# A change to a kernel

A Trainium2 kernel in raw Bass. Each change is traced through the code before it is run; then its result is given, and at the end why.

## The inputs

From the reference program:

~~~python
kernel_name = 'mk_flamingo_gated_d1_seqx_r8_3b58e6'
~~~

The reference program's inputs, by name, type and shape:

~~~text
x: float32 [8, 128, 512]
ctx_4096: float32 [8, 128, 512]
mask_BxSxS2_bk0: bool [8, 128, 128]
g_xattn: float32 [1]
g_ffn: float32 [1]
L0_xattn_position_bias: float32 [32, 128, 128]
L0_xattn_ln_weight: float32 [512]
L0_xattn_w_q: float32 [4096, 512]
L0_xattn_w_k: float32 [4096, 512]
L0_xattn_w_v: float32 [4096, 512]
L0_xattn_w_out: float32 [512, 4096]
L0_ffn_base_W: float32 [512, 512]
L0_ffn_gate_W: float32 [28, 512]
L0_ffn_lora_A: float32 [28, 8, 512]
L0_ffn_lora_B: float32 [28, 512, 8]
~~~

## The kernel

This version passes the check below. Parts that the changes do not touch are left out, as marked.

~~~python
from contextlib import ExitStack
import concourse.bass as bass
from concourse import mybir
F32 = mybir.dt.float32
F32R = mybir.dt.float32r
U8 = mybir.dt.uint8
U32 = mybir.dt.uint32
ALU = mybir.AluOpType
ACT = mybir.ActivationFunctionType
AX = mybir.AxisListType
P = 128
B, S, D = 8, 128, 512
H, DH = 32, 128
# ... lines 14 to 17 left out
T = B * S
C = D // P
HP = 2
NPH = H // HP
HALF = T // 2
UNITS = HP * 2
BU = B // 2
VC = B // 2
PROJ0 = 2 * UNITS + VC
PROJ = UNITS + VC
BANKS = 4
WQ, WK, WV, WO = range(4)
# ... lines 30 to 32 left out
ERH = ER // 2
G = B // 2
WARM = 9
LG = 256
NQ = NPH - 1
PRODUCTS = 7
POSTS = 5
# ... lines 40 to 42 left out
def build(nc, x, ctx_t, weights, bias, mask, g_x, g_f, ln_w, out):
    ctx = ExitStack()
    with ctx:
# ... lines 46 to 55 left out
        qt, kt = sb("qt", [P, HP, T]), sb("kt", [P, HP, T])
# ... lines 57 to 59 left out
        bias_sb = sb("bias_sb", [P, HP, S])
        comb = sb("comb", [P, HP, B, S])
        mask_u8 = sb("mask_u8", [P, B, S], U8)
        mask_add = sb("mask_add", [P, B, S])
        row_any = sb("row_any", [P, B])
        attn = sb("attn", [P, C * T])
        neg_max, row_sum, row_scale = (sb(n, [P, UNITS, BU]) for n in ("neg_max", "row_sum", "row_scale"))
# ... lines 67 to 80 left out
        score_ps = [bank(f"score_ps{i}") for i in range(2)]
        turn_ps, pv_ps = bank("turn_ps"), bank("pv_ps")
        proj_ps = [bank(f"proj_ps{i}") for i in range(BANKS)]
        q_spill = nc.dram_tensor("q_spill", (NPH, P, HP, T), F32, kind="Internal").ap()
        probs = attn[:, 0:UNITS * BU * S].rearrange("p (n b s) -> p n b s", n=UNITS, b=BU)
        probs_t = attn[:, UNITS * BU * S:].rearrange("p (t j b s) -> p t j b s", t=2, j=HP, b=BU)
# ... lines 87 to 100 left out
        ctx_raw = [t[:, i, :] for t in (qt, kt) for i in range(HP)]
        xn = comb[:, :, :, :].rearrange("p h (a b) s -> p (h a) (b s)", b=D // S)
        xf = v_sb[:, :, :].rearrange("p (i n) d -> p i (n d)", n=2)
        result = attn[:, 0:UNITS * D].rearrange("p (n d) -> p n d", n=UNITS)
        x_again = [w_raw[:, i // 2, (i % 2) * D:(i % 2 + 1) * D] for i in range(6)] + [qt[:, 0, i * D:(i + 1) * D] for i in range(2)]
        base_w = [w[:, 0:2, :].rearrange("p a (c n) -> p (a c) n", n=D) for w in (w_hi, w_lo)]
        lg_w = [w[:, 2, :].rearrange("p (c n) -> p c n", n=LG) for w in (w_hi, w_lo)]
        lb_w = [w[0:ERH, 3, :].rearrange("p (e n) -> p e n", n=D) for w in (w_hi, w_lo)]
        xn_ps = [score_ps[0], score_ps[1], turn_ps, pv_ps]
        at_last = (ct_hi, ct_lo)
# ... lines 111 to 119 stand in the diff
        def half(t):
            return slice(t * HALF, (t + 1) * HALF)
        def lg_ps(i):
            return (turn_ps, pv_ps)[i % G // 2][:, (i % 2) * LG:(i % 2 + 1) * LG]
        hgt_ps = proj_ps[3][0:ERH, :].rearrange("p (i e s) -> p i e s", i=2, e=2)
# ... lines 125 to 132 left out
        q_prod, q_copied, q_post, q_in = sem("q_prod"), sem("q_copied"), sem("q_post"), sem("q_in")
        q_stored = {k: sem(f"q_stored{k[0]}{k[1]}") for k in ((0, 0), (0, 1), (1, 0), (1, 1))}
        bias_in, mask_in, small_in = sem("bias_in"), sem("mask_in"), sem("small_in")
# ... lines 136 to 147 left out
        proj_done, proj_copied = sem("proj_done"), sem("proj_copied")
        scores_done, biased, max_done = sem("scores_done"), sem("biased"), sem("max_done")
        exp_done, scaled, probs_done = sem("exp_done"), sem("scaled"), sem("probs_done")
# ... lines 151 to 160 left out
        def _(sp):
            def load_w(k, p):
                sp.dma_start(w_raw[:, k, :], weights[p, k] if isinstance(p, int)
# ... lines 164 to 168 left out
            sp.dma_start(w_raw[:, WK, 0:WN // 2], weights[0, WK][:, 0:WN // 2]).then_inc(wk_half_in, 16)
            load_ctx(0, 0)
            load_ctx(1, 0)
            sp.dma_start(w_raw[:, WK, WN // 2:WN], weights[0, WK][:, WN // 2:WN]).then_inc(w_in[WK], 16)
# ... lines 173 to 181 left out
            sp.dma_start(lnw[:, :], ln_w.rearrange("(a n) -> a n", a=1).to_broadcast([P, D])).then_inc(small_in, 16)
            sp.dma_start(gates[:, 0:1], g_x.rearrange("(a n) -> a n", a=1).to_broadcast([P, 1])).then_inc(small_in, 16)
            sp.dma_start(gates[:, 1:2], g_f.rearrange("(a n) -> a n", a=1).to_broadcast([P, 1])).then_inc(small_in, 16)
            load_w(WQ, 0)
            sp.dma_start(mask_u8[:, :, :], mask.rearrange("b q k -> q b k")).then_inc(mask_in, 16)
            sp.dma_start(bias_sb[:, :, :], bias[0]).then_inc(bias_in, 16)
            sp.wait_ge(wv_half_lo, 1)
            for k in (WK, WV, WQ):
# ... lines 190 to 195 left out
            def store_q(i, j, t):
                to = q_spill[i + 1] if isinstance(i, int) else q_spill[bass.ds(i + 1, 1)].rearrange("a p j t -> p (a j) t")
                sp.dma_start(to[:, j, half(t)], q_buf[:, j, half(t)]).then_inc(q_stored[j, t], 16)
            load_forms(0)
            def q_phase(i):
                sp.wait_ge(q_copied, i * COPIES + 3)
                store_q(i, 0, 0)
                if not isinstance(i, int) or i < NQ - 1:
                    load_forms(i + 1)
                sp.wait_ge(q_post, i * POSTS + 2)
                store_q(i, 0, 1)
                sp.wait_ge(q_post, i * POSTS + 4)
                store_q(i, 1, 0)
                sp.wait_ge(q_post, i * POSTS + 5)
                store_q(i, 1, 1)
            q_phase(0)
            with sp.Fori(1, NQ - 1) as i:
                q_phase(i)
            sp.wait_ge(qs_lo, NQ * SF)
            load_w(WO, 0)
            q_phase(NQ - 1)
            def load_bias(p):
                sp.wait_ge(comb_done, p * HP)
                sp.dma_start(bias_sb[:, :, :], bias[p] if isinstance(p, int)
# ... lines 220 to 223 left out
            def load_q(p):
                sp.wait_ge(scores_done, p * UNITS)
                sp.dma_start(qt[:, :, :], q_spill[p] if isinstance(p, int)
                             else q_spill[bass.ds(p, 1)].rearrange("a p j t -> p (a j) t")).then_inc(q_in, 16)
            load_bias(1)
            for k in (WK, WV):
                refill(k, 2)
            refill(WO, 1)
            for s in q_stored.values():
                sp.wait_ge(s, 16 * NQ)
            with sp.Fori(1, LAST) as p:
                load_q(p)
                load_bias(p + 1)
                refill(WK, p + 2)
# ... lines 238 to 257 left out
        def _(pool):
# ... lines 259 to 265 left out
            def rest(k, p, hi=None, lo=None):
                hi, lo = (w_hi[:, k, :], w_lo[:, k, :]) if hi is None else (hi, lo)
                pool.wait_ge(w_hi_done[k], p + 1)
                pool.tensor_tensor(lo, w_raw[:, k, :], hi.bitcast(F32), ALU.subtract).then_inc(w_lo_done[k], 1)
            def add_mask(p):
                pool.wait_ge(bias_in, (p + 1) * 16)
                for j in range(HP):
                    if isinstance(p, int) and p == 0:
# ... lines 274 to 276 left out
                    pool.tensor_tensor(comb[:, j, :, :], mask_add[:, :, :],
                                       bias_sb[:, j:j + 1, :].to_broadcast([P, B, S]), ALU.add).then_inc(comb_done, 1)
# ... lines 279 to 281 left out
            pool.wait_ge(wv_half_hi, 1)
            pool.tensor_tensor(w_lo[:, WV, 0:WN // 2], w_raw[:, WV, 0:WN // 2], w_hi[:, WV, 0:WN // 2].bitcast(F32),
                               ALU.subtract).then_inc(wv_half_lo, 1)
            pool.wait_ge(pow_const, 1)
# ... lines 286 to 292 stand in the diff
                if not isinstance(i, int) or i:
                    pool.wait_ge(qs_hi, i * SF)
                    pool.wait_ge(qs_lo, i * SF)
                pool.tensor_tensor(s[0], wq_block(1, 0), wq_block(1, 1), ALU.add).then_inc(s_step, 1)
# ... lines 297 to 305 left out
            s_forms(0)
            rest_s(0, 0, 0)
            pool.wait_ge(t_hi_done, 2)
            pool.tensor_tensor(tf_lo[:, 3, :, :], t_raw[3], tf_hi[:, 3, :, :].bitcast(F32), ALU.subtract).then_inc(t_lo_pool, 1)
            rest_s(0, 1, 1)
            rest_s(0, 2, 3)
            rest_s(0, 3, 2)
            def q_phase(i):
                s_forms(i + 1)
                rest_s(i + 1, 0, 0)
                rest_s(i + 1, 1, 1)
                rest_s(i + 1, 2, 3)
# ... lines 318 to 323 stand in the diff
            add_mask(0)
            rest(WV, 1)
            rest(WO, 0)
            pool.wait_ge(w_hi_done[WQ], 2)
            pool.tensor_tensor(w_lo[:, WQ, :], w_raw[:, WQ, :], w_hi[:, WQ, :].bitcast(F32), ALU.subtract).then_inc(w_lo_done[WQ], 1)
            with pool.Fori(1, LAST) as p:
                add_mask(p)
                for k in (WK, WV):
                    rest(k, p + 1)
                rest(WO, p)
            add_mask(LAST)
            rest(WK, NPH)
            rest(WO, LAST, *wo_last)
            rest(WV, NPH)
            for g in range(2):
                inverse_root(3 + g, slice(g * G, (g + 1) * G), 1)
                if g == 0:
                    rest(WO, NPH)
        @block.scalar
        def _(act):
            def lead(k, p, hi=None):
                act.wait_ge(w_in[k], (p + 1) * 16)
                act.activation(w_hi[:, k, :] if hi is None else hi, w_raw[:, k, :], ACT.Copy).then_inc(w_hi_done[k], 1)
            def copy_proj(p, n, i, dst):
                act.wait_ge(proj_done, n + 1 if isinstance(p, int) and p == 0 else so_far(p) + (n + 1))
                act.activation(dst, proj_ps[i][:, :], ACT.Copy).then_inc(proj_copied, 1)
            def q_at(u):
                return qt[:, u % HP, half(u // HP)]
            def k_at(u):
                return kt[:, u % HP, half(u // HP)]
            def v_dst(m):
                return v_sb[:, 2 * m:2 * m + 2, :].rearrange("p b d -> p (b d)")
            def exps(a, u):
                act.wait_ge(max_done, a * UNITS + (u + 1))
                for i in range(BU):
                    e = act.activation(probs[:, u, i, :], probs[:, u, i, :], ACT.Exp,
                                       bias=neg_max[:, u, i:i + 1], accum_out=row_sum[:, u, i:i + 1])
                e.then_inc(exp_done, 1)
            def lead_at(a, u, hi=at_hi):
                act.wait_ge(pv_done, a * UNITS + (u + 1))
                act.activation(hi[:, u % HP, half(u // HP)], pv_bank(a, u)[:, :], ACT.Copy).then_inc(at_hi_done, 1)
# ... lines 365 to 378 left out
            act.activation(w_hi[:, WK, 0:WN // 2], w_raw[:, WK, 0:WN // 2], ACT.Copy).then_inc(wk_half_hi, 1)
            lead_ctx(0, 0)
            lead_ctx(1, 0)
            act.wait_ge(w_in[WK], 16)
            act.activation(w_hi[:, WK, WN // 2:WN], w_raw[:, WK, WN // 2:WN], ACT.Copy).then_inc(w_hi_done[WK], 1)
# ... lines 384 to 387 left out
            for m in range(2):
                copy_proj(0, m, m, k_at(m))
# ... lines 390 to 392 left out
            for m in range(2, UNITS):
                copy_proj(0, m, m, k_at(m))
            for m in range(2):
                copy_proj(0, UNITS + m, m, v_dst(m))
            act.wait_ge(small_in, 48)
            act.activation(tanh_g[:, :], gates[:, :], ACT.Tanh).then_inc(tanh_done, 1)
            lead(WQ, 0)
# ... lines 400 to 403 left out
            copy_proj(0, UNITS + 2, 2, v_dst(2))
            for i in range(G):
                raw_xt(i)
            copy_proj(0, UNITS + 3, 0, q_at(0))
            for i in range(G, B):
                lead_xt(i)
# ... lines 410 to 416 stand in the diff
            def lead_s(i, n):
                act.wait_ge(s_step, i * SF + (n + 1))
                act.activation(columns(w_hi, WO, n), columns(w_raw, WO, n), ACT.Copy).then_inc(qs_hi, 1)
            def lead_t(n):
# ... lines 421 to 437 stand in the diff
                act.activation(dst, ps[:, :], ACT.Copy).then_inc(q_copied, 1)
            def q_phase(i):
                first, last = (isinstance(i, int) and i == k for k in (0, NQ - 1))
                product(i, 1)
                if not first:
                    act.wait_ge(q_post, i * POSTS - 2)
                copy_product(i, s_copy, p1_ps)
                if first:
                    lead_t(1)
                elif not last:
                    lead_a(i + 1, 0, 0, 0)
                product(i, 2)
                if first:
                    act.wait_ge(t_lo_pool, 1)
                else:
# ... lines 453 to 460 stand in the diff
                product(i, 3)
                if first:
                    act.wait_ge(t_done, TF)
                else:
                    act.wait_ge(q_stored[0, 0], i * 16)
                copy_product(i, q_buf[:, 0, half(0)], p1_ps)
                if last:
                    return
                lead_a(i + 1, 1, 0, 1)
                product(i, 4)
                lead_a(i + 1, 2, 1, 1)
                product(i, 5)
                lead_s(i + 1, 1)
                product(i, 6)
                lead_s(i + 1, 3)
                product(i, 7)
                lead_s(i + 1, 2)
# ... lines 478 to 483 stand in the diff
            lead(WO, 0)
            act.wait_ge(w_in[WQ], 16 * (NPH + 1))
            act.activation(w_hi[:, WQ, :], w_raw[:, WQ, :], ACT.Copy).then_inc(w_hi_done[WQ], 1)
            def iteration(p):
                a = p - 1
                def chunk(n):
# ... lines 490 to 497 stand in the diff
                chunk(3)
                lead(WK, p + 1)
                lead_at(a, 0)
                lead_at(a, 1)
                chunk(UNITS)
                if isinstance(p, int):
                    return
                chunk(UNITS + 1)
                lead_at(a, 2)
                lead_at(a, 3)
                chunk(UNITS + 2)
                chunk(UNITS + 3)
                lead(WV, p + 1)
                act.wait_ge(out_done, p * B)
                lead(WO, p)
            with act.Fori(1, LAST) as p:
                iteration(p)
            iteration(LAST)
            def last_v(m):
                copy_proj(LAST, UNITS + m, m, v_dst(m))
            exps(LAST, 0)
            last_v(1)
            exps(LAST, 1)
            lead_at(LAST - 1, 2)
# ... lines 522 to 534 stand in the diff
                if i >= G:
                    act.wait_ge(xf_turned, i - G + 1)
                act.activation(xf[:, i % G, :], acc[:, i, :], ACT.Identity, bias=shift[:, i:i + 1],
                               scale=root[:, 0, i:i + 1]).then_inc(xf_done, 1)
            def lead_xf(i):
                act.wait_ge(xf_turned, i + 1)
                act.activation(xt_hi[:, :, i * P:(i + 1) * P], score_ps[i % 2][:, :].rearrange("p (c s) -> p c s", c=C),
# ... lines 542 to 555 left out
            lead(WO, NPH)
# ... lines 557 to 567 left out
        def _(dve):
            steps = [0]
            def ordered(ins):
                steps[0] += 1
                ins.then_inc(dve_step, 1)
                dve.wait_ge(dve_step, steps[0])
            def refine(n, at, kinds):
                v, r, t = (b[:, 0:kinds, at] for b in (root_of, root, newton))
                dve.wait_ge(rstd0_done, n)
                ordered(dve.tensor_tensor(t, r, r, ALU.mult))
                ordered(dve.scalar_tensor_tensor(out=t, in0=t, scalar=-0.5, in1=v, op0=ALU.mult, op1=ALU.mult))
                ordered(dve.scalar_tensor_tensor(out=r, in0=t, scalar=1.5, in1=r, op0=ALU.add, op1=ALU.mult))
            def variances(at):
                for i in range(at.start, at.stop):
                    ordered(dve.bn_aggr(mean_var[:, i, :], stats[:, i, :]))
# ... lines 583 to 590 left out
            rest_w(WK, slice(0, WN // 2), wk_half_hi, wk_half_lo)
            rest_ctx(0, 0)
            rest_ctx(1, 0)
            rest_w(WK, slice(WN // 2, WN), w_hi_done[WK], w_lo_done[WK])
# ... lines 595 to 609 left out
            def x_variances(g):
                at, _ = group(g)
                ordered(variances(at))
                ordered(dve.reciprocal(newton[:, 1, at], root_of[:, 0, at]))
                ordered(dve.tensor_tensor(newton[:, 1, at], newton[:, 1, at], mean_var[:, at, 1], ALU.mult))
                dve.tensor_scalar(root_of[:, 1, at], newton[:, 1, at], EPS, None, ALU.add).then_inc(var_done, 1)
            def norm_x(g, tiles):
                def layer(i):
                    dve.tensor_scalar(acc[:, i, :], acc[:, i, :], mean_var[:, i, 0:1], root[:, 0, i:i + 1],
                                      ALU.subtract, ALU.mult).then_inc(acc_done, 1)
                layer(tiles[0])
                for i in tiles:
# ... lines 622 to 626 left out
                    dve.scalar_tensor_tensor(out=xn[:, i % G, :], in0=acc[:, i, :], scalar=root[:, 1, i:i + 1], in1=lnw[:, :],
                                             op0=ALU.mult, op1=ALU.mult).then_inc(xn_done, 1)
            first, second = group(0)[0], group(1)[0]
            x_stats(0)
            ordered(x_stats(1))
# ... lines 632 to 637 left out
            ordered(x_stats(3))
# ... lines 639 to 653 left out
            def rest_a(i, n, j, k):
                dve.wait_ge(qa_hi, i * AF + (n + 1))
                dve.tensor_tensor(columns(w_lo, WQ, n), wq_block(j, k), columns(w_hi, WQ, n).bitcast(F32),
                                  ALU.subtract).then_inc(qa_lo, 1)
            dve.wait_ge(xt_raw_done, B)
            t_form(0, b_block(0, 1), b_block(0, 0))
            dve.wait_ge(t_done, 1)
# ... lines 661 to 672 stand in the diff
                if j is not None and not (isinstance(i, int) and i == 0):
                    dve.wait_ge(q_stored[j, t], i * 16)
                dve.tensor_tensor(dst, ps, add, ALU.add).then_inc(q_post, 1)
            def q_phase(i):
                last = isinstance(i, int) and i == NQ - 1
                if not last:
                    rest_a(i + 1, 0, 0, 0)
                    rest_a(i + 1, 1, 0, 1)
                dve.wait_ge(q_copied, i * COPIES + 1)
                dve.wait_ge(t_lo_dve, 3) if isinstance(i, int) and i == 0 else dve.wait_ge(q_post, i * POSTS)
                post(i, 5, t_sum, p6_ps[:, :], s_copy)
                if not last:
                    rest_a(i + 1, 2, 1, 1)
                dve.wait_ge(q_post, i * POSTS + 1)
                post(i, 6, q_buf[:, 0, half(1)], p5_ps[:, :], t_sum, 0, 1)
                post(i, 7, v_sum, p6_ps[:, :], s_copy)
                dve.wait_ge(q_post, i * POSTS + 3)
                post(i, 4, q_buf[:, 1, half(0)], p2_ps[:, :], v_sum, 1, 0)
# ... lines 691 to 708 stand in the diff
            def normalise(a, u):
# ... lines 710 to 721 stand in the diff
                    for k in range(0, S, Q32):
                        tr = dve.transpose(probs_t[k:k + Q32, t, :, :, q:q + Q32].rearrange("k j b q -> k (j b) q"),
                                           probs[q:q + Q32, HP * t:HP * t + HP, :, k:k + Q32].rearrange("q j b k -> q (j b) k"))
                tr.then_inc(turn_copied, 1)
            def copy_turned(a, u):
                dve.wait_ge(turned, u + 1)
                dve.tensor_copy(probs_t[:, u // HP, u % HP, :, :], turn_ps[:, :].rearrange("p (b s) -> p b s", b=BU)).then_inc(turn_copied, 1)
            def rest_at(a, u, hi=at_hi, lo=at_lo):
                dve.wait_ge(at_hi_done, a * UNITS + (u + 1))
                to = (slice(0, P), u % HP, half(u // HP))
                dve.tensor_tensor(lo[to], pv_bank(a, u)[:, :], hi[to].bitcast(F32), ALU.subtract).then_inc(at_split, 1)
            def add_out(a, b):
# ... lines 734 to 759 stand in the diff
            dve.wait_ge(acc_done, B * LAST)
            def residual(i):
                dve.wait_ge(x2_in[i], 16)
                dve.scalar_tensor_tensor(out=acc[:, i, :], in0=acc[:, i, :], scalar=tanh_g[:, 0:1], in1=x_again[i],
                                         op0=ALU.mult, op1=ALU.add).then_inc(resid_done, 1)
            def last_out(i):
                dve.wait_ge(resid_done, i + 1)
                dve.wait_ge(out_done, (LAST - 1) * B + i + 1)
                dve.scalar_tensor_tensor(out=acc[:, i, :], in0=proj_ps[i % BANKS][:, :], scalar=tanh_g[:, 0:1],
                                         in1=acc[:, i, :], op0=ALU.mult, op1=ALU.add).then_inc(acc_done, 1)
            def statistics(i):
                dve.wait_ge(acc_done, B * LAST + i + 1)
                return dve.bn_stats(stats[:, i, :], acc[:, i, :])
            def second_norm(g):
                at = slice(g * G, (g + 1) * G)
                refine(3 + g, at, 1)
                dve.scalar_tensor_tensor(out=shift[:, at], in0=mean_var[:, at, 0], scalar=-1.0, in1=root[:, 0, at],
                                         op0=ALU.mult, op1=ALU.mult).then_inc(shift_done, 1)
            def best(g):
# ... lines 779 to 781 left out
                ordered(m)
# ... lines 783 to 786 left out
                ordered(m)
                ordered(dve.tensor_copy(top_f[:, at, :], top_i[:, at, :]))
            def gate(g):
                at = slice(g * G, (g + 1) * G)
                dve.wait_ge(e_gap_done, g + 1)
                ordered(dve.tensor_scalar(gate1[:, at], e_gap[:, at], 1.0, 1.0 / SCALING, ALU.add, ALU.mult))
                ordered(dve.reciprocal(gate1[:, at], gate1[:, at]))
                ordered(dve.tensor_tensor(gate2[:, at], gate1[:, at], e_gap[:, at], ALU.mult))
                for i in range(g * G, (g + 1) * G):
                    dve.tensor_scalar(pick1[:, i % G, :], expert_id[:, :], top_f[:, i, 0:1], gate1[:, i:i + 1], ALU.is_equal, ALU.mult)
                    m = dve.tensor_scalar(pick2[:, i % G, :], expert_id[:, :], top_f[:, i, 1:2], gate2[:, i:i + 1],
                                          ALU.is_equal, ALU.mult)
                ordered(m)
                ordered(dve.tensor_tensor(pick1[:, :, :], pick1[:, :, :], pick2[:, :, :], ALU.add))
                for i in range(g * G, (g + 1) * G):
                    if g:
                        dve.wait_ge(hg_turned, (i - G) // 2 + 1)
                    dve.tensor_tensor(hg[:, i % G, :].rearrange("p (e r) -> p e r", r=R),
                                      lg_ps(i)[:, 0:ER].rearrange("p (e r) -> p e r", r=R),
                                      pick1[:, i % G, :].unsqueeze(2).to_broadcast([P, E, R]), ALU.mult).then_inc(hg_done, 1)
# ... lines 807 to 810 left out
            def finish(i):
# ... lines 812 to 814 left out
                dve.scalar_tensor_tensor(out=result[:, i % UNITS, :], in0=proj_ps[i % 3][:, :], scalar=tanh_g[:, 1:2],
                                         in1=acc[:, i, :], op0=ALU.mult, op1=ALU.add).then_inc(final_done, 1)
            def last_rest(u):
                rest_at(LAST, u, *at_last)
            def out_and_statistics(i):
                last_out(i)
                return statistics(i)
# ... lines 822 to 850 stand in the diff
            second_norm(0)
            for i in range(5, B):
                residual(i)
            out_and_statistics(4)
            rest_xf(0)
            rest_xf(1)
            out_and_statistics(5)
            rest_xf(2)
            rest_xf(3)
            out_and_statistics(6)
            ordered(out_and_statistics(7))
# ... lines 862 to 881 left out
        def _(pe):
            def split_product(o, lhs, rhs, terms, each=None, start=True, stop=True):
                for n in range(terms):
                    if each:
                        each(n)
                    for m, (l, r) in enumerate(((0, 0), (1, 0), (0, 1))):
                        mm = pe.matmul(o, lhs(l, n), rhs(r, n), start=(start and n == 0 and m == 0),
                                       stop=(stop and n == terms - 1 and m == 2))
                return mm
            w2, xt2, ct2, at2 = (w_hi, w_lo), (xt_hi, xt_lo), (ct_hi, ct_lo), (at_hi, at_lo)
            def q_or_k(u, k, i, each=None):
                act2, j = (xt2, ct2)[k == WK], u % HP
                mm = split_product(proj_ps[i][:, :], lambda s, c: w2[s][:, k, c * HP * DH + j * DH:c * HP * DH + (j + 1) * DH],
                                   lambda s, c: act2[s][:, c, half(u // HP)], C, each)
                return mm
            def v_one(b, i, each=None):
                return split_product(proj_ps[i][:, (b % 2) * HP * DH:(b % 2 + 1) * HP * DH],
                                     lambda s, c: ct2[s][:, c, b * P:(b + 1) * P],
                                     lambda s, c: w2[s][:, WV, c * HP * DH:(c + 1) * HP * DH], C, each)
            def v_pair(m, i):
                v_one(2 * m, i)
# ... lines 903 to 913 stand in the diff
                pe.wait_ge(probs_done, a * UNITS + (u + 1))
                if u == 0:
                    pe.wait_ge(at_split, a * UNITS)
                for i in range(BU):
                    mm = pe.transpose(turn_ps[:, i * S:(i + 1) * S], probs[:, u, i, :], ident[:, :])
                mm.then_inc(turned, 1)
            def pv(a, u):
                j, t = u % HP, u // HP
                if isinstance(a, int) and a == LAST:
                    pe.wait_ge(turn_copied, LAST * 2 + (u + 1))
# ... lines 924 to 930 stand in the diff
                    mm = pe.matmul(pv_bank(a, u)[:, i * S:(i + 1) * S], v_sb[:, b, j * DH:(j + 1) * DH], probs_t[:, t, j, i, :],
                                   start=True, stop=True)
                mm.then_inc(pv_done, 1)
            def out_proj(p, b, opens=False):
                pe.wait_ge(at_split, p * UNITS - (HP if b < BU else 0))
                if b < BANKS:
                    pe.wait_ge(proj_copied, so_far(p) + (UNITS + b + 1))
                else:
                    pe.wait_ge(acc_done, p * B + (b + 1 - BANKS))
                mm = split_product(proj_ps[b % BANKS][:, :], lambda s, j: at2[s][:, j, b * P:(b + 1) * P],
                                   lambda s, j: w2[s][:, WO, j * D:(j + 1) * D], HP, stop=not opens)
                mm.then_inc(first_share if opens else out_done, 1)
            def last_out(b):
                pe.wait_ge(at_split, NPH * UNITS - (HP if b < BU else 0))
                mm = split_product(proj_ps[b % BANKS][:, :], lambda s, j: at_last[s][:, j, b * P:(b + 1) * P],
                                   lambda s, j: wo_last[s][:, j * D:(j + 1) * D], HP, start=False)
                mm.then_inc(out_done, 1)
            def turn_xn(i):
# ... lines 949 to 952 left out
                for c in range(C):
                    mm = pe.transpose(xn_ps[i % G][:, c * P:(c + 1) * P], xn[:, i % G, c * P:(c + 1) * P], ident[:, :])
                mm.then_inc(xt_turned, 1)
            def k_pieces(t):
                def wait(c):
                    if t == 0 and c == 0:
                        pe.wait_ge(wk_half_lo, 1)
                    if t == 0 and c == 2:
                        pe.wait_ge(w_lo_done[WK], 1)
# ... lines 962 to 964 left out
            for _ in range(WARM):
                pe.matmul(score_ps[0][:, 0:P], ident[:, :], ident[:, :], start=True, stop=True)
            for t in range(2):
                wait = k_pieces(t)
                for c in range(C):
                    wait(c)
                    for j in range(HP):
                        o = proj_ps[t * HP + j][:, :]
                        at = slice(c * HP * DH + j * DH, c * HP * DH + (j + 1) * DH)
                        for n, (l, r) in enumerate(((0, 0), (1, 0), (0, 1))):
                            mm = pe.matmul(o, w2[l][:, WK, at], ct2[r][:, c, half(t)], start=(c == 0 and n == 0), stop=(c == C - 1 and n == 2))
                        if c == C - 1:
                            mm.then_inc(proj_done, 1)
# ... lines 978 to 982 left out
            for m in range(3):
                pe.wait_ge(proj_copied, m + 1)
# ... lines 985 to 988 left out
                v_one(2 * m + 1, m).then_inc(proj_done, 1)
            turn_xn(2)
            turn_xn(3)
            pe.wait_ge(proj_copied, UNITS)
# ... lines 993 to 995 left out
            pe.wait_ge(proj_copied, UNITS + 1)
            q_or_k(0, WQ, 0).then_inc(proj_done, 1)
# ... lines 998 to 1003 left out
            pe.wait_ge(proj_copied, UNITS + 2)
            q_or_k(1, WQ, 1, turn_rows).then_inc(proj_done, 1)
            pe.wait_ge(proj_copied, UNITS + 3)
            pe.wait_ge(xt_lo_done, B)
            q_or_k(2, WQ, 2).then_inc(proj_done, 1)
            pe.wait_ge(proj_copied, UNITS + 4)
            q_or_k(3, WQ, 0).then_inc(proj_done, 1)
            v_one(7, 3).then_inc(proj_done, 1)
# ... lines 1012 to 1017 left out
            def product(o, w, x, start):
                for c in range(2):
                    for m, (l, r) in enumerate(((0, 0), (1, 0), (0, 1))):
                        mm = pe.matmul(o[:, :], w[l][:, c, :], x[r][:, c, :], start=(start and c == 0 and m == 0),
                                       stop=(c == 1 and m == 2), skip_group_check=not start)
                mm.then_inc(q_prod, 1)
            def q_phase(i):
                first = isinstance(i, int) and i == 0
                pe.wait_ge(qa_lo, i * AF + 1)
                pe.wait_ge(proj_copied, UNITS + 5) if first else pe.wait_ge(q_copied, i * COPIES)
                product(p1_ps, A11, B11, True)
                pe.wait_ge(qs_lo, i * SF + 1)
                if first:
                    pe.wait_ge(t_lo_dve, 1)
                    pe.wait_ge(proj_copied, UNITS + 7)
                else:
                    pe.wait_ge(q_post, i * POSTS - 3)
# ... lines 1035 to 1041 left out
                else:
                    pe.wait_ge(q_post, i * POSTS - 1)
                product(p2_ps, A22, T4, True)
                pe.wait_ge(qs_lo, i * SF + 2)
                if first:
                    pe.wait_ge(t_lo_dve, 2)
                    pe.wait_ge(proj_copied, PROJ0)
                else:
                    pe.wait_ge(q_post, i * POSTS - 2)
# ... lines 1051 to 1057 left out
                pe.wait_ge(q_post, i * POSTS + 1)
                product(p6_ps, S3, T3, False)
            q_phase(0)
            with pe.Fori(1, NQ - 1) as i:
                q_phase(i)
            q_phase(NQ - 1)
            def iteration(p):
                a = p - 1
                def chunk(n):
                    if n < BANKS:
                        pe.wait_ge(acc_done, (p - 1) * B + (B - BANKS + n + 1))
                    else:
                        pe.wait_ge(proj_copied, so_far(p) + (n - BANKS + 1))
                    if n == 0:
                        pe.wait_ge(w_lo_done[WK], p + 1)
                    if n == UNITS:
                        pe.wait_ge(w_lo_done[WV], p + 1)
                    if n < UNITS:
# ... lines 1076 to 1097 stand in the diff
                pv(a, 2)
                pv(a, 3)
                pe.wait_ge(w_lo_done[WO], p)
                for b in range(B):
                    out_proj(p, b)
                pe.wait_ge(q_in, p * 16)
            with pe.Fori(1, LAST) as p:
                iteration(p)
            chunk = iteration(LAST)
            pe.wait_ge(proj_copied, so_far(LAST) + UNITS)
# ... lines 1108 to 1138 stand in the diff
            def turn_xf(i):
                pe.wait_ge(xf_done, i + 1)
                if i >= 2:
                    pe.wait_ge(xf_lo_done, i - 1)
                for c in range(C):
                    mm = pe.transpose(score_ps[i % 2][:, c * P:(c + 1) * P], xf[:, i % G, c * P:(c + 1) * P], ident[:, :])
                mm.then_inc(xf_turned, 1)
# ... lines 1146 to 1164 left out
            def turn_hg(n):
# ... lines 1166 to 1168 left out
                for i in range(2):
                    for e in range(2):
                        mm = pe.transpose(hgt_ps[:, i, e, :], hg[:, (2 * n + i) % G, e * ERH:(e + 1) * ERH], ident[:, :])
                mm.then_inc(hg_turned, 1)
            def lora(i):
                pe.wait_ge(hg_lo_done, i // 2 + 1)
                o = proj_ps[i % 3][:, :]
                for e in range(2):
                    for m, (l, r) in enumerate(((0, 0), (1, 0), (0, 1))):
                        mm = pe.matmul(o, (hgt_hi, hgt_lo)[l][:, i % 2, e, :], lb_w[r][:, e, :], start=False, stop=(e == 1 and m == 2))
                mm.then_inc(ffn_done, 1)
            last_out(4)
            turn_xf(0)
            turn_xf(1)
            last_out(5)
            turn_xf(2)
            turn_xf(3)
            for k in (WQ, WK, WV):
                pe.wait_ge(w_lo_done[k], NPH + 1 if k != WQ else 2)
            last_out(6)
            last_out(7)
# ... lines 1190 to 1218 left out
def kernel(**inputs):
# ... lines 1220 to 1226 left out
    for k, name in ((WQ, "w_q"), (WK, "w_k"), (WV, "w_v")):
# ... lines 1228 to 1237 left out
    arrays = {
# ... lines 1239 to 1241 left out
        "bias": np.ascontiguousarray(a["L0_xattn_position_bias"].reshape(NPH, HP, S, S).transpose(0, 2, 1, 3)),
# ... lines 1243 to 1247 left out
    out = nc.dram_tensor("out", (B, S, D), F32, kind="ExternalOutput").ap()
# ... lines 1249 to 1251 left out
~~~

## The check

Each version is built for the chip and then run in the instruction-level simulator with its race detector on. The run must end, and the outputs must be finite and agree with the reference within bounds. A version can fail by a data race, a semaphore race, a deadlock, NaN or inf, wrong values, a read of memory that it has not written, or a refusal by the build. The simulator fills memory that was never written with NaN and refuses most reads of bytes that still belong to an earlier tile.

## Change 1, to the kernel above

~~~diff
--- before.py
+++ after.py
@@ -111,9 +111,11 @@
         wo_last = (ct_hi[:, HP, :], ct_lo[:, HP, :])
         LAST = NPH - 1
         def pv_bank(a, u):
-            if isinstance(a, int):
-                return pv_ps if a == LAST else (pv_ps, turn_ps)[u % 2]
-            return (pv_ps, turn_ps, score_ps[0], score_ps[1])[u]
+            if isinstance(a, int) and a >= LAST - 1:
+                return pv_ps if a == LAST else (turn_ps, pv_ps)[u % 2]
+            return (turn_ps, pv_ps, score_ps[0], score_ps[1])[u]
+        def score_bank(a, u):
+            return score_ps[u % 2] if isinstance(a, int) and a == LAST else (turn_ps, pv_ps, score_ps[0], score_ps[1])[u]
         def so_far(p):
             return PROJ0 + (p - 1) * PROJ
         p1_ps, p2_ps, p5_ps, p6_ps = proj_ps[1], proj_ps[2], proj_ps[0], proj_ps[3]
@@ -286,7 +288,6 @@
             for g in range(2):
                 inverse_root(g + 1, slice(g * G, (g + 1) * G), 2)
             rest(WQ, 0)
-            rest(WK, 1)
             def s_forms(i):
                 s = [columns(w_raw, WO, n) for n in range(SF)]
                 pool.wait_ge(w_in[WQ], i * 16 + 32)
@@ -318,6 +319,7 @@
                 rest_s(i + 1, 3, 2)
             with pool.Fori(0, NQ - 1) as i:
                 q_phase(i)
+            rest(WK, 1)
             pool.wait_ge(mask_in, 16)
             pool.tensor_scalar(mask_add[:, :, :], mask_u8[:, :, :], 1.0, -NEG, ALU.subtract, ALU.mult).then_inc(mask_done, 1)
             pool.wait_ge(mask_done, 1)
@@ -410,7 +412,6 @@
             copy_proj(0, UNITS + 4, 1, q_at(1))
             for i in range(G, B):
                 raw_xt(i)
-            lead(WK, 1)
             def lead_a(i, n, j, k):
                 act.wait_ge(w_in[WQ], i * 16 + 32)
                 act.activation(columns(w_hi, WQ, n), wq_block(j, k), ACT.Copy).then_inc(qa_hi, 1)
@@ -421,17 +422,17 @@
                 act.wait_ge(t_done, (1, 2, 4, 3)[n])
                 act.activation(tf_hi[:, n, :, :], t_raw[n], ACT.Copy).then_inc(t_hi_done, 1)
             lead_s(0, 0)
+            copy_proj(0, UNITS + 5, 2, q_at(2))
+            lead_t(0)
             lead_s(0, 1)
+            act.wait_ge(proj_done, PROJ0 - 1)
+            lead_a(0, 0, 0, 0)
+            lead_t(3)
+            lead_a(0, 1, 0, 1)
+            copy_proj(0, UNITS + 6, 0, q_at(3))
+            lead_a(0, 2, 1, 1)
             lead_s(0, 3)
             lead_s(0, 2)
-            copy_proj(0, UNITS + 5, 2, q_at(2))
-            lead_t(0)
-            act.wait_ge(proj_done, PROJ0 - 1)
-            lead_a(0, 0, 0, 0)
-            copy_proj(0, UNITS + 6, 0, q_at(3))
-            lead_t(3)
-            lead_a(0, 1, 0, 1)
-            lead_a(0, 2, 1, 1)
             def product(i, n):
                 act.wait_ge(q_prod, i * PRODUCTS + n)
             def copy_product(i, dst, ps):
@@ -453,8 +454,8 @@
                     act.wait_ge(q_post, i * POSTS)
                 copy_product(i, w_copy, p5_ps)
                 if first:
+                    copy_proj(0, PROJ0 - 1, 3, v_dst(3))
                     lead_t(2)
-                    copy_proj(0, PROJ0 - 1, 3, v_dst(3))
                     lead_a(1, 0, 0, 0)
                 if not last:
                     lead_s(i + 1, 0)
@@ -478,6 +479,7 @@
             q_phase(0)
             with act.Fori(1, NQ - 1) as i:
                 q_phase(i)
+            lead(WK, 1)
             q_phase(NQ - 1)
             lead(WV, 1)
             product(NQ - 1, 7)
@@ -490,8 +492,8 @@
                     copy_proj(p, n, n % BANKS, k_at(n) if n < UNITS else v_dst(n - UNITS))
                 exps(a, 0)
                 exps(a, 1)
+                exps(a, 2)
                 chunk(0)
-                exps(a, 2)
                 exps(a, 3)
                 chunk(1)
                 chunk(2)
@@ -522,13 +524,13 @@
             lead_at(LAST - 1, 3)
             last_v(2)
             last_v(3)
+            exps(LAST, 2)
             lead(WO, LAST, wo_last[0])
+            exps(LAST, 3)
             lead_at(LAST, 0, at_last[0])
-            exps(LAST, 2)
+            lead_at(LAST, 1, at_last[0])
+            lead_at(LAST, 2, at_last[0])
             lead(WV, NPH)
-            lead_at(LAST, 1, at_last[0])
-            exps(LAST, 3)
-            lead_at(LAST, 2, at_last[0])
             lead_at(LAST, 3, at_last[0])
             def norm_xf(i):
                 act.wait_ge(shift_done, i // G + 1)
@@ -661,12 +663,12 @@
             t_form(1, b_block(1, 1), t_raw[0])
             dve.wait_ge(t_done, 2)
             t_form(3, b_block(1, 0), t_raw[1])
+            rest_a(0, 0, 0, 0)
             rest_t(0, 1)
+            rest_a(0, 1, 0, 1)
+            rest_a(0, 2, 1, 1)
             t_form(2, b_block(1, 1), b_block(0, 1))
-            rest_a(0, 0, 0, 0)
-            rest_a(0, 1, 0, 1)
             rest_t(1, 3)
-            rest_a(0, 2, 1, 1)
             rest_t(2, 4)
             def post(i, n, dst, ps, add, j=None, t=None):
                 dve.wait_ge(q_prod, i * PRODUCTS + n)
@@ -691,18 +693,18 @@
                 dve.wait_ge(q_copied, i * COPIES + 2)
                 post(i, 2, q_buf[:, 1, half(1)], w_copy, v_sum, 1, 1)
             q_phase(0)
+            dve.wait_ge(mask_in, 16)
+            ordered(dve.tensor_reduce(row_any[:, :], mask_u8[:, :, :], AX.X, ALU.max))
             with dve.Fori(1, NQ - 1) as i:
                 q_phase(i)
             q_phase(NQ - 1)
-            dve.wait_ge(mask_in, 16)
-            ordered(dve.tensor_reduce(row_any[:, :], mask_u8[:, :, :], AX.X, ALU.max))
-            for s in q_stored.values():
-                dve.wait_ge(s, 16 * NQ)
             def add_bias(a, u):
                 j, t = u % HP, u // HP
                 dve.wait_ge(scores_done, a * UNITS + (u + 1))
+                if isinstance(a, int) and a == 0:
+                    dve.wait_ge(q_stored[u // 2, u % 2], 16 * NQ)
                 dve.wait_ge(comb_done, a * HP + (j + 1))
-                dve.tensor_tensor(probs[:, u, :, :], score_ps[u % 2][:, :].rearrange("p (b s) -> p b s", b=BU),
+                dve.tensor_tensor(probs[:, u, :, :], score_bank(a, u)[:, :].rearrange("p (b s) -> p b s", b=BU),
                                   comb[:, j, t * BU:(t + 1) * BU, :], ALU.add).then_inc(biased, 1)
                 dve.wait_ge(biased, a * UNITS + (u + 1))
                 dve.tensor_reduce(neg_max[:, u, :], probs[:, u, :, :], AX.X, ALU.max, negate=True).then_inc(max_done, 1)
@@ -710,12 +712,12 @@
                 t = u // HP
                 dve.wait_ge(exp_done, a * UNITS + (u + 1))
                 dve.reciprocal(row_scale[:, u, :], row_sum[:, u, :]).then_inc(scaled, 1)
-                dve.wait_ge(scaled, a * (2 * UNITS) + (2 * u + 1))
-                dve.tensor_tensor(row_scale[:, u, :], row_scale[:, u, :], row_any[:, t * BU:(t + 1) * BU],
-                                  ALU.mult).then_inc(scaled, 1)
-                dve.wait_ge(scaled, a * (2 * UNITS) + (2 * u + 2))
-                dve.tensor_tensor(probs[:, u, :, :], probs[:, u, :, :],
-                                  row_scale[:, u, :].unsqueeze(2).to_broadcast([P, BU, S]), ALU.mult).then_inc(probs_done, 1)
+                dve.wait_ge(scaled, a * UNITS + (u + 1))
+                for i in range(BU):
+                    b = t * BU + i
+                    n = dve.tensor_scalar(probs[:, u, i, :], probs[:, u, i, :], row_scale[:, u, i:i + 1], row_any[:, b:b + 1],
+                                          ALU.mult, ALU.mult)
+                n.then_inc(probs_done, 1)
             def turn_probs(a, t):
                 dve.wait_ge(probs_done, a * UNITS + (HP * t + HP))
                 for q in range(0, S, Q32):
@@ -734,26 +736,32 @@
                 dve.wait_ge(out_done, a * B + (b + 1))
                 dve.tensor_tensor(acc[:, b, :], proj_ps[b % BANKS][:, :], acc[:, b, :], ALU.add).then_inc(acc_done, 1)
             def iteration(a):
-                for u in range(UNITS):
-                    add_bias(a, u)
+                last = isinstance(a, int) and a == LAST - 1
+                add_bias(a, 0)
+                add_bias(a, 1)
+                add_bias(a, 2)
                 normalise(a, 0)
                 normalise(a, 1)
+                add_bias(a, 3)
                 turn_probs(a, 0)
                 normalise(a, 2)
                 normalise(a, 3)
-                if isinstance(a, int):
-                    add_bias(a + 1, 0)
-                    add_bias(a + 1, 1)
+                if last:
+                    add_bias(LAST, 0)
+                    add_bias(LAST, 1)
+                    rest_at(a, 0)
+                    rest_at(a, 1)
                 turn_probs(a, 1)
+                if last:
+                    return
                 rest_at(a, 0)
                 rest_at(a, 1)
-                if isinstance(a, int):
-                    return
                 rest_at(a, 2)
                 rest_at(a, 3)
                 for b in range(B):
                     add_out(a, b)
-            with dve.Fori(0, LAST - 1) as a:
+            iteration(0)
+            with dve.Fori(1, LAST - 1) as a:
                 iteration(a)
             iteration(LAST - 1)
             dve.wait_ge(tanh_done, 1)
@@ -822,29 +830,28 @@
             def rest_xf(i):
                 rest_xt(i, xf_hi_done, xf_lo_done, score_ps)
             normalise(LAST, 0)
+            normalise(LAST, 1)
             rest_at(LAST - 1, 2)
             rest_at(LAST - 1, 3)
             add_bias(LAST, 2)
-            normalise(LAST, 1)
+            add_bias(LAST, 3)
             copy_turned(LAST, 0)
             residual(0)
-            last_rest(0)
             copy_turned(LAST, 1)
             normalise(LAST, 2)
+            last_rest(0)
             residual(1)
-            add_bias(LAST, 3)
+            normalise(LAST, 3)
+            copy_turned(LAST, 2)
             last_rest(1)
             residual(2)
-            normalise(LAST, 3)
-            copy_turned(LAST, 2)
+            copy_turned(LAST, 3)
+            last_rest(2)
             residual(3)
             out_and_statistics(0)
-            last_rest(2)
-            last_out(1)
-            copy_turned(LAST, 3)
-            statistics(1)
+            last_rest(3)
+            out_and_statistics(1)
             out_and_statistics(2)
-            last_rest(3)
             ordered(out_and_statistics(3))
             variances(first).then_inc(var_done, 1)
             residual(4)
@@ -903,11 +910,11 @@
                 v_one(2 * m + 1, i).then_inc(proj_done, 1)
             def scores(a, u):
                 j, t = u % HP, u // HP
-                if u >= 2:
+                if isinstance(a, int) and a == LAST and u >= 2:
                     pe.wait_ge(biased, a * UNITS + (u - 1))
                 for i in range(BU):
                     b = t * BU + i
-                    mm = pe.matmul(score_ps[u % 2][:, i * S:(i + 1) * S], qt[:, j, b * S:(b + 1) * S], kt[:, j, b * S:(b + 1) * S],
+                    mm = pe.matmul(score_bank(a, u)[:, i * S:(i + 1) * S], qt[:, j, b * S:(b + 1) * S], kt[:, j, b * S:(b + 1) * S],
                                    start=True, stop=True)
                 mm.then_inc(scores_done, 1)
             def turn(a, u):
@@ -924,7 +931,7 @@
                     pe.wait_ge(at_split, a * UNITS + u)
                 else:
                     pe.wait_ge(turn_copied, a * 2 + (t + 1))
-                    if isinstance(a, int) and u >= 2:
+                    if isinstance(a, int) and a == LAST - 1 and u >= 2:
                         pe.wait_ge(at_split, a * UNITS + (u - 1))
                 for i in range(BU):
                     b = t * BU + i
@@ -1076,22 +1083,21 @@
                         q_or_k(n, WK, n).then_inc(proj_done, 1)
                     else:
                         v_pair(n - UNITS, n % BANKS)
-                scores(a, 0)
-                scores(a, 1)
+                for u in range(UNITS):
+                    scores(a, u)
                 pe.wait_ge(q_copied, NQ * COPIES)
-                pe.wait_ge(q_post, NQ * POSTS)
+                pe.wait_ge(q_post, NQ * POSTS - 3)
                 chunk(0)
-                scores(a, 2)
-                scores(a, 3)
                 chunk(1)
+                pe.wait_ge(q_post, NQ * POSTS - 1)
                 chunk(2)
                 chunk(3)
                 chunk(UNITS)
+                if isinstance(p, int):
+                    return chunk
                 pe.wait_ge(proj_copied, so_far(p))
                 pv(a, 0)
                 pv(a, 1)
-                if isinstance(p, int):
-                    return chunk
                 chunk(UNITS + 1)
                 chunk(UNITS + 2)
                 chunk(UNITS + 3)
@@ -1108,31 +1114,34 @@
             pe.wait_ge(q_in, LAST * 16)
             scores(LAST, 0)
             scores(LAST, 1)
+            pe.wait_ge(proj_copied, so_far(LAST))
+            pv(LAST - 1, 0)
+            pv(LAST - 1, 1)
             chunk(UNITS + 1)
             chunk(UNITS + 2)
             chunk(UNITS + 3)
             pv(LAST - 1, 2)
             pv(LAST - 1, 3)
+            scores(LAST, 2)
+            scores(LAST, 3)
             pe.wait_ge(w_lo_done[WO], LAST)
             out_proj(LAST, 0, True)
             turn(LAST, 0)
-            scores(LAST, 2)
             out_proj(LAST, 1, True)
             pe.wait_ge(proj_copied, so_far(LAST) + PROJ)
             pv(LAST, 0)
             turn(LAST, 1)
-            scores(LAST, 3)
+            out_proj(LAST, 2, True)
             pv(LAST, 1)
-            out_proj(LAST, 2, True)
+            turn(LAST, 2)
             out_proj(LAST, 3, True)
-            turn(LAST, 2)
+            pv(LAST, 2)
+            turn(LAST, 3)
             pe.wait_ge(w_lo_done[WO], NPH)
             last_out(0)
-            pv(LAST, 2)
             last_out(1)
-            turn(LAST, 3)
+            pv(LAST, 3)
             last_out(2)
-            pv(LAST, 3)
             last_out(3)
             for b in range(BANKS, B):
                 out_proj(LAST, b, True)
~~~

### Trace

1. Hunks in order.
 - Bank choice: `pv_bank` and the new `score_bank` spread four units over `turn_ps, pv_ps, score_ps[0], score_ps[1]`. Pass LAST-1 puts pv in `turn_ps`/`pv_ps`, and pass LAST puts scores in `score_ps[u % 2]`.
 - Pool: `rest(WK, 1)` moves behind its loop. Scalar: `lead(WK, 1)` moves behind its q loop.
 - Scalar: the first `lead_s/lead_t/lead_a` and copies are reordered, `lead_t(2)` swaps with a copy, and exps move.
 - Scalar tail: `exps`, `lead_at` and `lead(WV, NPH)` are reordered.
 - Vector: `rest_a` moves ahead of `t_form(2)`, `row_any` is computed earlier, and the `q_stored` waits go per unit into `add_bias`.
 - Vector: `normalise` uses four two-scalar instructions with one `scaled` increment. The iteration is reordered, pass 0 is peeled, and the tail is reordered.
 - PE: all four scores come first, `q_post` waits are weaker, pv of LAST-1 moves out, and the tail is reordered.

2. Constants: NPH = 16, LAST = 15, UNITS = 4, NQ = 15, POSTS = 5, PROJ0 = 12, PROJ = 8.

3. Do the engines agree on banks? Vector uses int 0, then symbolic 1..13, then int 14. PE and Scalar use symbolic 0..13, then int 14. Int 0 fails `a >= LAST - 1`, so it takes the same table. Pass 14 scores use the four-bank table everywhere, and its pv uses `(turn_ps, pv_ps)[u % 2]` everywhere. They agree.

4. Are scores of a+1 written over unread pv of a? Middle trip p = 5, a = 4: `out_proj(5, 4)` waits at_split 20, meaning all four `rest_at(4, u)` are complete, each after its Scalar `lead_at`. The scores of a = 5 follow on PE. That closes it. In the other direction, `pv(a, 0)` waits turn_copied a*2+1, and that producer sits behind all four `add_bias` on the Vector queue, so the score banks are free.

5. Scores no longer wait on `biased` in ordinary passes. `scores(15, 0)` writes `score_ps[0]`, which `add_bias(14, 2)` reads. PE waits `proj_copied, so_far(LAST) + UNITS`. Those copies follow `exps(14, 3)`, which waited max_done 60, so units 2 and 3 have been read. `scores(15, 2)` and `(15, 3)` keep waits biased 61 and 62.

6. kt overwrite: Scalar `chunk(0)` writes k unit 0 after `exps(a, 2)`, and `chunk(1)` follows `exps(a, 3)`. Each max implies that unit's scores finished. v_sb overwrite: `chunk(UNITS)` follows `lead_at(a, 1)`, so both t = 0 pv readers are complete. `last_v(2)` follows `lead_at(14, 3)`.

7. Weaker q waits at p = 1. The posts run 5, 6, 7, 4, 2. `NQ * POSTS - 3` = 72 means post 6 of the last product set is done, the last reader of `p5_ps` = proj_ps[0]. `p1_ps` is covered by q_copied 45. Value 74 covers post 7 (`p6_ps`) and post 4 (`p2_ps`) before `chunk(2)` and `chunk(3)`. The final post reads `w_copy`, which is no bank.

8. q_stored: unit u covers probs columns 512u. q_buf piece (j, t), if it lies in the first half of attn, is at 1024j + 512t, so u = 2j + t, matching `q_stored[u // 2, u % 2]`. The q_buf view is left out. `turn_probs(0, 0)` comes after all four add_bias, so probs_t is covered wherever q_buf lies. PE passes the symbol, but only Vector needs the wait, and pass 0 on Vector is the int call.

9. `row_any`: mask_u8 is a separate allocation, its load is issued before the q phase, and `ordered` is outside the loop. In `normalise`, both pointer scalars are fp32, so they share a dtype, as the Trainium skill (VectorE, Scalar operands) demands of two in one instruction. The reciprocal increments `scaled` once, and the wait is a*4+u+1, so counts match. probs times scale times any is the same product. `probs_done` is attached to the last instruction of an in-order queue.

10. Start of the q phase. t_hi_done order is still 0, 3, 1, 2, so Pool's `t_hi_done, 2` still covers form 3. qs order is still blocks 0, 1, 3, 2. Vector's rest_a 0 meets Scalar's lead_a 0, which precedes `lead_t(3)`, whose t_done 3 is already formed. lead_a 2 follows the copy needing proj_done 11, which PE gives after proj_copied 8. rest_t(1, 3) needs `lead_t(1)`, behind product 1, which needs qa_lo 1, already given. No cycle.

11. `t_form(2)` now follows `rest_a(0, 0)`, so product 1 and `copy_product(0, s_copy)` may precede it. Does s_copy overlap the raw x blocks or t_raw[2]? Those views are left out. q_buf's copy waits `t_done, TF`, w_copy waits t_lo_pool and t_sum waits t_lo_dve 3, all explicit. s_copy has no such wait, which suggests separate bytes, but no printed line proves it. This stays a risk.

12. WK: Pool and Scalar both reach it after their loops, which do not depend on it. PE first needs w_lo_done[WK] 2 at `chunk(0)`. The fill was loaded early and refill(WK, 2) comes later. No cycle.

13. Pass 14 order. Vector issues add_bias(15, 0), (15, 1), then rest_at(14, 0). PE issues chunk(UNITS), scores(15, 0), (15, 1), pv(14, 0) with turn_copied 29. load_q(15) waits scores_done 60, which is satisfied. pv(14, 2) waits at_split 57, and pv(14, 3) waits 58, both given inside the Vector iteration. turn_probs(14, 1) gives turn_copied 30.

14. Tail. PE runs turn 0, pv 0 (turn_copied 31), turn 1, pv 1 (32, at_split 61), turn 2, pv 2 (33, 62), turn 3, last_out 0, last_out 1, pv 3 (34, 63). Vector gives copy 0, copy 1, normalise 2, rest 0, normalise 3, copy 2, rest 1, copy 3, rest 2, out 0, rest 3. Each item precedes its dependent. `last_out(0)` needs at_split 62, from rest 1. turn_ps is rewritten only after the copy that the preceding pv waited on.

15. Scalar tail: exps(15, 3) before lead_at 0 needs max 64, and add_bias(15, 3) precedes last_rest(0). `lead(WV, NPH)` now follows pv 2, which needs copy 2, behind residual(0) and residual(1). Those use w_raw slot WQ; residual 4 and 5 use slot WV and come later. Sync's x loads are left out; in ascending order no cycle forms. The ct writes stay behind last_v(3).

16. Weighing: nothing printed fails. The riskiest new access is the four-bank scores against pv of the preceding pass, closed by `pe.wait_ge(at_split, p * UNITS - (HP if b < BU else 0))` at b = 4. The left-out s_copy view, and then the sync tail, carry the remaining doubt, the first as a possible data race. The forecast is a pass.

Verdict before the run: it passes the check (chance of passing: 80 in 100).

### Result

The version passed the check. It also gave the right result on a Trainium2 chip.

## Why change 1 passed

A near version deadlocked:

~~~text
DeadlockException: Deadlock detected!
simulate(): machine quiescent with 20 timeline(s) still parked — deadlock:
  Core 0: ACT waits for PL, PL waits for ACT.
  The program has branches, so an instruction said to be still to come may never run.
  Core 0: ACT is stuck at I-524 (Activation, kernel.py:420): s_step (Sem126) is 4 and must be >= 5. PL I-319 (TensorTensor, kernel.py:297) would add 1, but comes 6 instructions after I-302, whe
~~~

From that version to this one:

~~~diff
--- before.py
+++ after.py
@@ -312,5 +312,4 @@
             rest_s(0, 2, 3)
             rest_s(0, 3, 2)
-            rest(WK, 1)
             def q_phase(i):
                 s_forms(i + 1)
@@ -321,4 +320,5 @@
             with pool.Fori(0, NQ - 1) as i:
                 q_phase(i)
+            rest(WK, 1)
             pool.wait_ge(mask_in, 16)
             pool.tensor_scalar(mask_add[:, :, :], mask_u8[:, :, :], 1.0, -NEG, ALU.subtract, ALU.mult).then_inc(mask_done, 1)
@@ -478,7 +478,7 @@
                 lead_s(i + 1, 2)
             q_phase(0)
-            lead(WK, 1)
             with act.Fori(1, NQ - 1) as i:
                 q_phase(i)
+            lead(WK, 1)
             q_phase(NQ - 1)
             lead(WV, 1)
~~~

The easiest place to break is the moved split of the second WK fill. Pool's `rest(WK, 1)` waits `w_hi_done[WK]` at 2, which only Scalar's `lead(WK, 1)` gives. Scalar's `q_phase(0)` issues `lead_s(1, 0)`, which waits `s_step` at SF + 1. Pool's `s_forms(1)`, in its loop, raises that.

In the near version `rest(WK, 1)` stood before Pool's loop, and `lead(WK, 1)` after Scalar's `q_phase(0)`. Pool waited for Scalar, and Scalar for Pool. The message shows this: `s_step` is 4 and must be 5, and the Pool add comes 6 instructions after I-302. The text is cut there; I-302 is likely the subtraction in `rest(WK, 1)`.

Here `rest(WK, 1)` follows `pool.Fori(0, NQ - 1)`. That loop makes the forms of sets 1 to 14, and for the high parts needs only Scalar's `lead_s` of sets up to 14, all issued ahead of or in Scalar's phases 0 to 13, before `lead(WK, 1)`. The kernel before the change was protected otherwise: `lead(WK, 1)` stood ahead of `lead_a` and of every q phase.

The rule comes from the code and the message: a wait queued ahead of work must not need an increment that the other engine issues only after needing that work. Moving only one of the two lines further is not run.

The trace in hindsight. Step 12 decided it: both engines reach WK "after their loops, which do not depend on it". That is true, but it neither quotes the waits nor names the `s_step` dependence of Scalar on Pool that the near version hit, and step 16 ranks another access riskiest.

One sentence of step 5 is too broad: "Those copies follow `exps(14, 3)`" fails for the copy in `chunk(0)`, which Scalar issues before `exps(a, 3)`. The wait for all four copies needs the one in `chunk(3)`, which does follow it, so the step's conclusion holds. Recounted: q_post 72 and 74, at_split 57, 58, 61, 62, 63, turn_copied 29 to 34, max_done 60 and 64.

Steps 8, 11 and 15 leaned on left-out lines: the q_buf view, the s_copy view, and the sync loads. The pass with the race detector on settles in the simulator the s_copy race doubt and the tail's cycle doubt. The chip run shows only a right result there.

To carry over. When a split's producer and consumer on two in-order engines are both moved across a software-pipelined loop, check that every increment the loop's other side needs before it issues the awaited increment is issued before the moved wait. List the loop's cross-engine waits in both directions, including the peeled first and last phases.
